# A change to a kernel

A Trainium2 kernel in raw Bass. Each change is traced through the code before it is run; then its result is given, and at the end why.

## The inputs

From the reference program:

~~~python
kernel_name = 'mk_conv_preact_d2_conv_nchw128_r4_6f4025'
_drawn_inputs = setup_inputs
def setup_inputs(seed: int=0):
    np.random.seed(seed)
    _w = jnp.asarray
    def _rec_inputs():
        import jax
        import jax.numpy as jnp
        _gk = jax.random.key(seed)
        x = -7.109e-05 + 0.9999 * jax.random.normal(jax.random.fold_in(_gk, 1), (8, 32, 64, 64), jnp.float32)
        return x
    x = _rec_inputs()
    def _L0_conv_setup():
        import jax, jax.numpy as jnp
        import numpy as np
        B, CIN, COUT, NH, M1, M2, H, W = (8, 32, 32, 1, 32, 32, 64, 64)
        HC = COUT // NH
        key = jax.random.key(seed)
        k1, k2, k3 = jax.random.split(key, 3)
        x = jax.random.normal(k1, (B, CIN, H, W), jnp.float32)
        scales = jnp.asarray(0.01 * 2.0 ** np.arange(NH), jnp.float32)
        weight = jax.random.normal(k2, (NH, HC, HC, M1, M2), jnp.float32) * scales[:, None, None, None, None]
        fc_w = jax.random.normal(k3, (COUT, CIN), jnp.float32) * np.float32(np.sqrt(2.0 / (CIN + COUT)))
        fc_b = jnp.zeros((COUT,), jnp.float32)
        return {'x': x, 'weight': weight, 'fc_w': fc_w, 'fc_b': fc_b}
    _L0_conv_all = _L0_conv_setup()
    _L0_conv_in = {k: v for k, v in _L0_conv_all.items() if k in ('weight', 'fc_w', 'fc_b')}
    del _L0_conv_all
    def _L1_conv_setup():
        import jax, jax.numpy as jnp
        from jax import lax
        import numpy as np
        B, CIN, COUT, H, W = (16, 32, 32, 32, 32)
        K_NUM, KH, KW = (16, 3, 3)
        key = jax.random.key(seed)
        k1, k2, k3 = jax.random.split(key, 3)
        x = jax.random.normal(k1, (B, CIN, H, W), dtype=jnp.float32)
        dft_weight = jax.random.normal(k2, (K_NUM, COUT, CIN, KH, KW, 2), dtype=jnp.float32) * 0.1
        ksm_w = jax.random.normal(k3, (K_NUM, CIN), dtype=jnp.float32) * 0.05
        bias = jnp.zeros((COUT,), dtype=jnp.float32)
        fbm_scale = jnp.ones((1, COUT, 1, 1), dtype=jnp.float32)
        return {'x': x, 'dft_weight': dft_weight, 'ksm_w': ksm_w, 'bias': bias, 'fbm_scale': fbm_scale}
    _L1_conv_all = _L1_conv_setup()
    _L1_conv_in = {k: v for k, v in _L1_conv_all.items() if k in ('dft_weight', 'ksm_w', 'bias', 'fbm_scale')}
    del _L1_conv_all
    return {'x': x, 'L0_conv_weight': _L0_conv_in['weight'], 'L0_conv_fc_w': _L0_conv_in['fc_w'], 'L0_conv_fc_b': _L0_conv_in['fc_b'], 'L1_conv_dft_weight': _L1_conv_in['dft_weight'], 'L1_conv_ksm_w': _L1_conv_in['ksm_w'], 'L1_conv_bias': _L1_conv_in['bias'], 'L1_conv_fbm_scale': _L1_conv_in['fbm_scale']}
def setup_inputs(seed=0):
    import zlib
    import numpy as np
    out = dict(_drawn_inputs(seed))
    spreads = {'L0_conv_fc_b': (0.0, 0.1), 'L1_conv_bias': (0.0, 0.1), 'L1_conv_fbm_scale': (1.0, 0.2)}
    factors = {}
    for name, (base, spread) in spreads.items():
        noise = np.random.default_rng([zlib.crc32(name.encode()), seed]).standard_normal(out[name].shape)
        drawn = base * np.exp(spread * noise) if base else spread * noise
        out[name] = jnp.asarray(drawn.astype(out[name].dtype))
    for name, factor in factors.items():
        out[name] = (out[name] * factor).astype(out[name].dtype)
    return out
~~~

## The kernel

This version passes the check below. Parts that the changes do not touch are left out, as marked.

~~~python
from contextlib import ExitStack
import numpy as np
import concourse.bass as bass
from concourse import mybir
F32 = mybir.dt.float32
ALU = mybir.AluOpType
ACT = mybir.ActivationFunctionType
AX_X = mybir.AxisListType.X
B, C, H, W = 8, 32, 64, 64
M1 = 32
NPIX = H * W
EPS = 1e-5
K_NUM = 16
CLIP = 10.0
SLOTS = 3
WP = W + 2
UB = 16
SIN60 = float(np.sqrt(3.0) / 2)
CONSTS = ["fwd_h", "fwd_w", "pick", "inv_re", "inv_im", "inv_w", "mean_c", "eye", "spread"]
EPS1 = 128 * CONSTS.index("pick") + 96
LATE = 128 * CONSTS.index("inv_re")
MASK4 = 128 * len(CONSTS)
MASKK = MASK4 + 4
NCONST = MASKK + 4
TAP_N = 9 * 32 + 1
DFT_READ = 12
P_FC, P_KSM, P_FCB, P_BIAS, P_SCALE, P_SCALE_ROW = 0, 32, 48, 49, 50, 51
NPARAM = P_SCALE_ROW + 32
def constants():
    th = 2 * np.pi / H
    m = np.arange(M1)
    h = np.arange(H)
    out = np.zeros((128, NCONST), np.float64)
    def put(name, a):
        k = 128 * CONSTS.index(name)
        out[:, k:k + 128] = a.reshape(128, 128)
    a = np.zeros((2, H, 2, 2, 8, 4))
    for p in range(2):
        for mg in range(4):
            t = th * np.outer(h, 8 * mg + np.arange(8))
            a[p, :, 0, p, :, mg] = np.cos(t)
            a[p, :, 1, p, :, mg] = -np.sin(t)
    put("fwd_h", a)
    t = th * np.outer(h, m)
    a = np.zeros((2, W, 2, 2, M1))
    a[0, :, 0, 0], a[0, :, 0, 1] = np.cos(t), -np.sin(t)
    a[1, :, 0, 0], a[1, :, 0, 1] = np.sin(t), np.cos(t)
    put("fwd_w", a)
    for name, (fr, fi) in (("inv_re", (np.cos, lambda t: -np.sin(t))), ("inv_im", (np.sin, np.cos))):
        a = np.zeros((2, 8, 4, 2, 2, H))
        for x in range(2):
            for ml in range(8):
                for mg in range(4):
                    t = th * (8 * mg + ml) * h
                    a[x, ml, mg, 0, x] = fr(t)
                    a[x, ml, mg, 1, x] = fi(t)
        put(name, a)
    a = np.zeros((2, 2, M1, 2, W))
    weight = np.where(m == 0, 1.0, 2.0)[:, None] / NPIX
    for y in range(2):
        a[0, y, :, y] = weight * np.cos(th * np.outer(m, h))
        a[1, y, :, y] = -weight * np.sin(th * np.outer(m, h))
    put("inv_w", a)
    put("mean_c", np.tile(np.eye(32), (4, 4)) / NPIX)
    put("eye", np.tile(np.eye(32), (4, 4)))
    a = np.zeros((128, 4, 32))
    for k in range(K_NUM):
        a[k, k % 4] = 1
        out[k, MASKK + k // 4] = 1
    put("spread", a)
    for j in range(4):
        out[32 * j:32 * j + 32, MASK4 + j] = 1
    a = np.zeros((4, 32, 128))
    for c in range(32):
        a[:, c, [c, 32 + c, 64 + 2 * (c // 2), 65 + 2 * (c // 2)]] = 1 / NPIX
    put("pick", a)
    out[:, EPS1] = EPS
    return out.astype(np.float32)
def spectral_then_attention_conv(nc, x, w_modes, dft_w, params, consts, out):
    with ExitStack() as ctx:
        def sb(name, n):
            return ctx.enter_context(nc.sbuf_tensor(name, [128, n], F32))
        def sem(name):
            return ctx.enter_context(nc.semaphore(name))
        cst = sb("cst", NCONST)
        prm = sb("prm", NPARAM)
        x_buf = sb("x_buf", 4 * C * W)
        t_buf = sb("t_buf", 8192)
        y_buf = sb("y_buf", B * UB * WP)
        w_buf = sb("w_buf", B * (UB + 1) * WP)
        bd_buf = sb("bd_buf", 4096)
        q_buf = sb("q_buf", 4096)
        sq_trash, att_diag = q_buf[:, 0:2048], q_buf[:, 2048:2560]
        r_buf = sb("r_buf", 4096)
        taps = sb("taps", 4 * TAP_N)
        conv_w = [sb(f"conv_w{r}", B * 3 * 32) for r in range(2)]
        fc_diag = sb("fc_diag", 128)
        row_sq = sb("row_sq", 8 * 16)[:].rearrange("p (s c q) -> p s c q", s=4, q=2)
        stat1 = sb("stat1", 8 * 7)
        ones_re, ones_par, picked = sb("ones_re", 128), sb("ones_par", 128), sb("picked", 96)
        bconst = sb("bconst", 2)
        kern = sb("kern", 3 * 288 + 32)
        st2 = sb("st2", 160)
        def const(name):
            k = 128 * CONSTS.index(name)
            return cst[:, k:k + 128]
        mask4 = cst[:, MASK4:MASK4 + 4]
        eye32 = const("eye")[:, 0:32]
        xh = x_buf[:].rearrange("p (s c q w) -> p s c q w", s=4, c=16, q=2)
        xr = x_buf[:].rearrange("p (b u w) -> p b u w", b=B, u=UB)
        t_rows = t_buf[:].rearrange("p (g x h c) -> p g x h c", g=2, x=2, c=C)
        dft_sb = t_buf[:, 0:2304]
        dft_v = bd_buf[:, 0:2304].rearrange("p (r u v k) -> p r u v k", r=2, u=3, v=3)
        dft_t = bd_buf[:, 2304:2304 + 4 * 384].rearrange("p (t n) -> p t n", t=4)
        y_rows = y_buf[:, 0:8192].rearrange("p (b f c) -> p b f c", b=B, c=C)
        xa = y_buf[:].rearrange("p (b u w) -> p b u w", b=B, u=UB)
        xb = w_buf[:].rearrange("p (b u w) -> p b u w", b=B, u=UB + 1)
        modes = w_buf[:, 0:8192].rearrange("p (ml n xo) -> p ml n xo", xo=64, ml=4)
        bd = [t.rearrange("p (g x n b r) -> p g x n b r", n=M1, x=2, b=B, g=4)
              for t in (bd_buf[:], r_buf[:], x_buf[:, 0:4096], x_buf[:, 4096:8192])]
        zn = [t_buf[:, at:at + 512].rearrange("p (n b r) -> p n b r", n=M1, b=B) for at in (2304, 2816)]
        ost = bd_buf[:, 0:2048].rearrange("p (s n) -> p s n", s=2)
        def x_part(k):
            return xh[:, k // 2, 8 * (k % 2):8 * (k % 2) + 8]
        def x_squares(k):
            at = 1024 * (k % 2)
            return q_buf[:, at:at + 1024].rearrange("p (c q w) -> p c q w", q=2, w=W)
        mixed = q_buf[:].rearrange("p (nl b ml g) -> p nl b ml g", nl=8, b=B, ml=8)
        r_modes = r_buf[:].rearrange("p (g o y n) -> p g o y n", g=2, y=2, o=32)
        tap_n = taps[:].rearrange("p (k n) -> p k n", k=4)
        tap = tap_n[:, :, 0:288].rearrange("p k (t i) -> p k t i", t=9)
        cw = [t[:].rearrange("p (b k o) -> p b k o", b=B, k=3) for t in conv_w]
        mean1, var1, std1, rstd1, dc1, tmp1, msq1 = (stat1[:, 8 * k:8 * k + 8] for k in range(7))
        part = st2[:, 0:32].rearrange("p (g s b h) -> p g s b h", g=2, s=2, b=4)
        avg = st2[:, 32:48].rearrange("p (g s b) -> p g s b", g=2, s=2)
        names = ["rowsum", "var", "std", "rstd", "pool", "mdiag", "rdiag", "btot", "t", "centred", "const"]
        g2 = {k: st2[:, 48 + 8 * i:56 + 8 * i].rearrange("p (g b) -> p g b", g=2) for i, k in enumerate(names)}
        rd1, rsum = st2[:, 136:137], st2[:, 137:138]
        soft = sb("soft", 2 * 32)
        scale_row = prm[:, P_SCALE_ROW:P_SCALE_ROW + 32]
        scale_in = sb("scale_in", 32)
        slot = [ctx.enter_context(nc.psum_tensor(f"slot{i}", [128, 1024], F32)) for i in range(SLOTS)]
        small = ctx.enter_context(nc.psum_tensor("small", [128, 512], F32))
        aggp = ctx.enter_context(nc.psum_tensor("aggp", [128, 512], F32))
        stat_bank = aggp, small
        fwd_h_in = sem("fwd_h_in"); cst_in = sem("cst_in"); prm_in = sem("prm_in")
        fwd_w_in = sem("fwd_w_in")
        xh_in = [sem(f"xh_in{k}") for k in range(16)]
# ... lines 149 to 152 left out
        stored = [sem(f"stored{k}") for k in range(2)]
        f1_done = sem("f1_done"); stat_done = sem("stat_done"); f2_done = sem("f2_done")
        mix_done = sem("mix_done"); fc_done = sem("fc_done"); i1_done = sem("i1_done")
        i2_done = sem("i2_done"); sum_done = sem("sum_done"); logits_done = sem("logits_done")
        spread_done = sem("spread_done"); agg_done = sem("agg_done")
        conv_done = sem("conv_done"); bias_done = sem("bias_done")
        sq_ready = sem("sq_ready"); y_act = sem("y_act"); std_ready = sem("std_ready")
        mixed_ready = sem("mixed_ready"); r_act = sem("r_act"); t_act = sem("t_act")
        sq2_ready = sem("sq2_ready"); std2_ready = sem("std2_ready"); exp_ready = sem("exp_ready")
        w1_ready = sem("w1_ready"); out_act = sem("out_act")
        y_dve = sem("y_dve"); sq_used = sem("sq_used"); mixed_dve = sem("mixed_dve")
        var_ready = sem("var_ready"); bd_ready = sem("bd_ready"); fcd_ready = sem("fcd_ready")
        r_dve = sem("r_dve"); t_dve = sem("t_dve"); xa_ready = sem("xa_ready"); out_dve = sem("out_dve")
# ... lines 166 to 170 left out
        dve = sem("dve_done")
        ones_ready = sem("ones_ready"); stat_read = sem("stat_read"); zn_ready = sem("zn_ready"); bd_act = sem("bd_act")
        bd_zero = sem("bd_zero"); w_zero = sem("w_zero"); pool = sem("pool_done"); taps_ready = sem("taps_ready")
        users = [("f2", 0), ("f2", 1)] + [("f1", k) for k in range(8)] + [("f2", 2)]
        users += [("mix", k) for k in range(4)]
        users += [("fc", k) for k in range(4)]
        users += [("i1", k) for k in range(5)] + [("i2", k) for k in range(4)]
        users += [("i1", k) for k in range(5, 8)] + [("i2", k) for k in range(4, 8)]
        users += [("conv", b) for b in range(B)]
        slot_of = {}
        for u in users:
            slot_of[u] = len(slot_of) % SLOTS
        slot_of.update({("f1", k): 2 for k in range(8)})
        slot_of.update({("f2", k): k for k in range(3)})
        slot_of.update({("mix", k): k % 3 for k in range(4)})
        first = users.index(("fc", 0))
        slot_of.update({u: (slot_of["f2", 2] + n) % SLOTS for n, u in enumerate(users[first:])})
        freed = {"f1": lambda k: [(y_act, k + 1), (y_dve, k + 1)],
                 "f2": lambda k: [(bd_ready, 2 * (k + 1))],
                 "mix": lambda k: [(mixed_dve, 2 * k + 2)] if k < 3 else [(mixed_ready, 1), (mixed_dve, 7)],
                 "fc": lambda k: [(r_act, 2 * (k + 1)), (r_dve, 2 * (k + 1))],
                 "i1": lambda k: [(t_act, k + 1), (t_dve, k + 1)],
                 "i2": lambda k: [(xa_ready, 2 * (k + 1))],
                 "conv": lambda k: [(out_act, k + 1), (out_dve, k + 1)]}
        def take_slot(pe, user):
            before = [u for u in users[:users.index(user)] if slot_of[u] == slot_of[user]]
            if before:
                stage, k = before[-1]
                for s, v in freed[stage](k):
                    pe.wait_ge(s, v)
            return slot[slot_of[user]]
        def f2_bank(k, xx):
            if k == 3:
                return (aggp, small)[xx][:]
            return slot[slot_of["f2", k]][:, 512 * xx:512 * xx + 512]
        def mixed_part(ml, xx):
            ps = slot[slot_of["mix", ml]][:, 512 * xx:512 * xx + 512]
            return mixed[:, :, :, 4 * xx + ml, :], ps.rearrange("p (nl b g) -> p nl b g", nl=8, b=B)
        def turned(k, half, g):
            dst = r_modes[:, g].rearrange("p o y (nq nl) -> p y nq o nl", nq=4)[:, :, :, :, 2 * k + half]
            c0 = 512 * half + 256 * g
            return dst, slot[slot_of["fc", k]][:, c0:c0 + 256].rearrange("p (y q o) -> p y q o", y=2, q=4)
        def columns(k, side):
            g, c0 = k // 4, 8 * (k % 4)
            return (t_rows[:, g, :, :, c0 + 4 * side:c0 + 4 * side + 4],
                    slot[slot_of["i1", k]][:, 512 * side:512 * side + 512].rearrange("p (c x h) -> p x h c", c=4, x=2))
        def y_part(k, q):
            s, c0 = k // 2, 16 * (k % 2)
            return (y_rows[:, 2 * s + q, :, c0:c0 + 16],
                    slot[slot_of["f1", k]][:, 512 * q:512 * q + 512].rearrange("p (c f) -> p f c", c=16))
        def load_rows(eng, k, q):
            b, c0 = 2 * (k // 2) + q, 16 * (k % 2)
            eng.dma_start(x_part(k)[:, :, q, :], x[b, c0:c0 + 16].rearrange("(c x) h w -> (x h) c w", x=2)
                          ).then_inc(xh_in[2 * k + q], 16)
        block = ctx.enter_context(nc.Block())
        @block.sync
        def _(sp):
            sp.dma_start(cst[:, 0:128], consts[:, 0:128]).then_inc(fwd_h_in, 16)
            for k in range(8):
                for q in range(2):
                    load_rows(sp, k, q)
                if k == 1:
                    sp.dma_start(cst[:, 128:EPS1 + 1], consts[:, 128:EPS1 + 1]).then_inc(fwd_w_in, 16)
            for ml in range(4):
                sp.dma_start(modes[:, ml].rearrange("p n xo -> p (n xo)"), w_modes[:, ml]).then_inc(modes_in[ml], 16)
                if ml == 1:
                    sp.dma_start(cst[:, LATE:NCONST], consts[:, LATE:NCONST]).then_inc(cst_in, 16)
            sp.dma_start(dft_sb.rearrange("p (k n) -> p k n", k=4),
                         dft_w.rearrange("(kg kl) o i kh kw z -> (kl o) kg (i kh kw z)", kg=4)).then_inc(dft_in, 16)
            sp.dma_start(prm[:], params).then_inc(prm_in, 16)
            sp.wait_ge(f1_done, 16)
            sp.wait_ge(sq_ready, 9)
            for b in (0, 2, 1, 3, 4, 6, 5, 7):
                if b in (0, 4):
                    sp.wait_ge(mix_done, 6 if b == 0 else 8)
                for j in range(4):
                    sp.dma_start(xr[32 * j:32 * j + 32, b],
                                 x[b].rearrange("c (u j) w -> j c u w", j=4)[j]).then_inc(xr_in[2 * (b // 4) + b % 2], 16)
            for n, b in enumerate((0, 2, 1, 3, 4, 6, 5, 7)):
                sp.wait_ge(xa_ready, 4 * (n // 2 + 1))
                sp.dma_start(xb[0:64, b, 1:UB + 1, 1:W + 1], xa[64:128, b, :, 1:W + 1]).then_inc(xb_in[b], 16)
                sp.dma_start(xb[64:128, b, 0:UB, 1:W + 1], xa[0:64, b, :, 1:W + 1]).then_inc(xb_in[b], 16)
            for b in range(B):
                sp.wait_ge(out_act, b + 1)
                parts = 2 if b == B - 1 else 1
                for n in range(parts):
                    if n == parts - 1:
                        sp.wait_ge(out_dve, b + 1)
                    us = slice(UB // parts * n, UB // parts * (n + 1))
                    for j in range(4):
                        sp.dma_start(out[b].rearrange("c (u j) w -> j c u w", j=4)[j, :, us],
                                     ost[32 * j:32 * j + 32, b % 2].rearrange("c (u w) -> c u w", w=W)[:, us]
                                     ).then_inc(stored[b % 2], 16)
            sp.wait_ge(stored[0], 16 * 4 * (B // 2))
            sp.wait_ge(stored[1], 16 * 4 * (B // 2 + 1))
        @block.gpsimd
        def _(gp):
            for n, (ap, value) in enumerate(((ones_re[:], 0.0), (ones_re[0:64], 1.0), (ones_par[:], 0.0),
                                             (ones_par[0:64, 0:128:2], 1.0), (ones_par[64:128, 1:128:2], 1.0))):
                nc.gpsimd.memset(ap, value).then_inc(ones_ready, 1)
                gp.wait_ge(ones_ready, n + 1)
            nc.gpsimd.memset(bd_buf[:], 0.0).then_inc(bd_zero, 1)
            gp.wait_ge(bd_zero, 1)
            nc.gpsimd.memset(r_buf[:], 0.0).then_inc(bd_zero, 1)
            gp.wait_ge(bd_zero, 2)
            nc.gpsimd.memset(conv_w[0][96:128, :], 0.0).then_inc(w_zero, 1)
            gp.wait_ge(w_zero, 1)
            nc.gpsimd.memset(conv_w[1][0:32, :], 0.0).then_inc(w_zero, 1)
            gp.wait_ge(w_zero, 2)
            gp.wait_ge(f1_done, 16)
            gp.wait_ge(sq_ready, 9)
            gp.wait_ge(bd_ready, 1)
            nc.gpsimd.memset(x_buf[:, 0:4096], 0.0).then_inc(bd_zero, 1)
            gp.wait_ge(bd_zero, 3)
            nc.gpsimd.memset(x_buf[:, 4096:8192], 0.0).then_inc(bd_zero, 1)
            gp.wait_ge(bd_zero, 4)
            gp.wait_ge(dft_in, 16)
            gp.wait_ge(mix_done, 2)
            a = dft_sb.rearrange("p (k u v z) -> p z v u k", u=3, v=3, z=2)
            steps = 0
            def step(ins):
                nonlocal steps
                steps += 1
                ins.then_inc(pool, 1)
                gp.wait_ge(pool, steps)
            def tt(o, p, q, op):
                step(nc.gpsimd.tensor_tensor(o, p, q, op))
            def scaled(o, p, f):
                step(nc.gpsimd.tensor_scalar(o, p, f, None, ALU.mult))
            def n3(t):
                return dft_t[:, t, :].rearrange("p (u k) -> p u k", u=3)
            for z in range(2):
                tt(n3(z), a[:, z, 1], a[:, z, 2], ALU.add)
# ... lines 304 to 316 left out
            def row(kh):
                return tap[:, :, 3 * kh:3 * kh + 3, :].rearrange("p k t i -> p t k i")
            def by_kernel(t):
                return t.rearrange("p v (k i) -> p v k i", k=4)
            tt(n3(0), re[:, 1], re[:, 2], ALU.add)
            tt(n3(1), im[:, 1], im[:, 2], ALU.subtract)
# ... lines 323 to 330 left out
        def _(act):
            def copy_y(k):
                act.wait_ge(f1_done, 2 * k + 1)
                act.activation(*y_part(k, 0), ACT.Copy).then_inc(y_act, 1)
            def square_x(k, *qs):
                sq, src = x_squares(k), x_part(k)
                for q in qs:
                    act.wait_ge(xh_in[2 * k + q], 16)
                if len(qs) == 1:
                    sq, src = sq[:, :, qs[0]], src[:, :, qs[0]]
                if k >= 2:
                    act.wait_ge(sq_used, k - 1)
                act.activation(sq, src, ACT.Square).then_inc(sq_ready, 1)
# ... lines 344 to 349 left out
            act.wait_ge(var_ready, 1)
            act.activation(std1, var1, ACT.Sqrt, bias=cst[:, EPS1:EPS1 + 1]).then_inc(std_ready, 1)
            def blocks(n):
                k, xx = divmod(n, 2)
                act.wait_ge(zn_ready, n + 1)
                if k >= 2:
                    act.wait_ge(bd_zero, k + 1)
                for g in range(1, 4):
                    ps = slice(32 * g, 32 * g + 32)
                    ins = act.activation(bd[k][ps, g, xx], zn[n % 2][ps], ACT.Copy)
                ins.then_inc(bd_act, 1)
            act.wait_ge(bd_zero, 2)
# ... lines 362 to 369 left out
            def copy_t(k):
                act.wait_ge(i1_done, k + 1)
                if k == 0:
                    act.wait_ge(pool, DFT_READ)
                act.activation(*columns(k, 0), ACT.Copy).then_inc(t_act, 1)
            def squares(k, n):
                g, x, half = k // 4, (k // 2) % 2, k % 2
                act.wait_ge(xa_ready, 2 * k + 2)
                for y in range(2):
                    if n >= 1:
                        act.wait_ge(sq2_ready, 2 * n - 1 + y)
                    act.activation(sq_trash[:, 512 * y:512 * y + 512].rearrange("p (u w) -> p u w", u=8),
                                   xa[:, 4 * g + 2 * y + x, 8 * half:8 * half + 8, 1:W + 1], ACT.Square,
                                   accum_out=part[:, g, 1, 2 * y + x, half:half + 1]).then_inc(sq2_ready, 1)
            def finish_stats(g):
                act.wait_ge(var2_ready, g + 1)
                act.activation(g2["std"][:, g], g2["var"][:, g], ACT.Sqrt).then_inc(std2_ready, 1)
            def softmax(g):
                z = soft[0:K_NUM, 32 * g:32 * g + 32]
                act.wait_ge(logits_done, g + 1)
                act.activation(z[:, 0:4], small[0:K_NUM, 64:68], ACT.Exp, scale=-1.0 / NPIX).then_inc(exp_ready, 1)
                act.wait_ge(sigmoid_ready, g + 1)
                act.activation(z[:, 12:16], z[:, 8:12], ACT.Exp).then_inc(exp_ready, 1)
            def weights(g):
                act.wait_ge(kern_ready, g + 1)
                kt = kern[:, 576:864]
                for i in range(4):
                    for kh in range(3):
                        j = kh + 1
                        act.activation(conv_w[1][32 * j:32 * j + 32, 96 * (4 * g + i):96 * (4 * g + i) + 96],
                                       kt[32 * i:32 * i + 32, 96 * kh:96 * kh + 96], ACT.Copy).then_inc(w1_ready, 1)
            def out_copy(b):
                act.wait_ge(conv_done, 2 * b + 1)
                if b % 4 == 0:
                    act.wait_ge(bias_ready, b // 4 + 1)
                if b >= 2:
                    act.wait_ge(stored[b % 2], 64 * (b // 2))
                act.activation(ost[:, b % 2, 0:512], slot[slot_of["conv", b]][:, 0:512], ACT.Identity,
                               bias=g2["btot"][:, b // 4, b % 4:b % 4 + 1]).then_inc(out_act, 1)
# ... lines 409 to 429 left out
        def _(v):
            done = 0
            def chain(ins):
                nonlocal done
                done += 1
                ins.then_inc(dve, 1)
                v.wait_ge(dve, done)
            def copy_y(k):
                v.wait_ge(f1_done, 2 * k + 2)
                nc.vector.tensor_copy(*y_part(k, 1)).then_inc(y_dve, 1)
            def sum_squares(k, q=None):
                sq, dst = x_squares(k), row_sq[:, k // 2, 8 * (k % 2):8 * (k % 2) + 8]
                if q is not None:
                    sq, dst = sq[:, :, q], dst[:, :, q]
                v.wait_ge(sq_ready, k + 1 + (q or 0))
                nc.vector.tensor_reduce(dst, sq, AX_X, ALU.add).then_inc(sq_used, 1)
            def pick(s):
                v.wait_ge(stat_done, s + 1)
                nc.vector.tensor_tensor(picked[:], stat_bank[s % 2][:, 0:96], const("pick")[:, 0:96],
                                        ALU.mult).then_inc(stat_read, 1)
                v.wait_ge(stat_read, s + 1)
                nc.vector.tensor_reduce(msq1[:, 2 * s:2 * s + 2], picked[:, 64:96].rearrange("p (c q) -> p q c", q=2),
                                        AX_X, ALU.add)
                chain(nc.vector.tensor_reduce(mean1[:, 2 * s:2 * s + 2], picked[:, 0:64].rearrange("p (b c) -> p b c", b=2),
                                              AX_X, ALU.add))
# ... lines 455 to 498 left out
            for ml in range(4):
                for xx in range(2):
                    if (ml, xx) != (3, 0):
                        v.wait_ge(mix_done, 2 * ml + xx + 1)
                        nc.vector.tensor_copy(*mixed_part(ml, xx)).then_inc(mixed_dve, 1)
            for k in range(4):
                v.wait_ge(fc_done, 2 * k + 2)
                for g in range(2):
                    nc.vector.tensor_copy(*turned(k, 1, g)).then_inc(r_dve, 1)
            def copy_t(k):
                v.wait_ge(i1_done, k + 1 if k < 7 else 9)
                if k == 0:
                    v.wait_ge(pool, DFT_READ)
                nc.vector.tensor_copy(*columns(k, 1)).then_inc(t_dve, 1)
            def add_x(k):
                g, x, half = k // 4, (k // 2) % 2, k % 2
                v.wait_ge(i2_done, k + 1)
                ps = slot[slot_of["i2", k]][:].rearrange("p (u y w) -> p u y w", u=8, y=2)
                for y in range(2):
                    b = 4 * g + 2 * y + x
                    us = slice(8 * half, 8 * half + 8)
                    nc.vector.scalar_tensor_tensor(
                        out=xa[:, b, us, 1:W + 1], in0=ps[:, :, y, :], scalar=mean1[:, b:b + 1],
                        in1=xr[:, b, us, :], op0=ALU.subtract, op1=ALU.add,
                        accum_out=part[:, g, 0, 2 * y + x, half:half + 1]).then_inc(xa_ready, 1)
            def bcast(ap, *shape):
                whole = list(ap.shape) + list(shape)
                for _ in shape:
                    ap = ap.unsqueeze(len(ap.shape))
                return ap.broadcast_to(whole)
            def row_sums(g):
                v.wait_ge(xa_ready, 8 * (g + 1))
                chain(nc.vector.tensor_reduce(g2["rowsum"][:, g], part[:, g, 0], AX_X, ALU.add))
            def variance(g):
                mean, msq = avg[:, g, 0], avg[:, g, 1]
                v.wait_ge(sum_done, g + 1)
                chain(nc.vector.tensor_reduce(avg[:, g], small[:, 32:48].rearrange("p (s b h) -> p s b h", s=2, b=4),
                                              AX_X, ALU.add))
                chain(nc.vector.tensor_tensor(g2["t"][:, g], mean, mean, ALU.mult))
                nc.vector.scalar_tensor_tensor(out=g2["var"][:, g], in0=msq, scalar=EPS, in1=g2["t"][:, g],
                                               op0=ALU.add, op1=ALU.subtract).then_inc(var2_ready, 1)
            def pooled(g):
                chain(nc.vector.scalar_tensor_tensor(out=g2["centred"][:, g], in0=avg[:, g, 0], scalar=-float(NPIX // 4),
                                                     in1=g2["rowsum"][:, g], op0=ALU.mult, op1=ALU.add))
                v.wait_ge(std2_ready, g + 1)
                chain(nc.vector.reciprocal(g2["rstd"][:, g], g2["std"][:, g]))
                nc.vector.tensor_tensor(g2["pool"][:, g], g2["centred"][:, g], g2["rstd"][:, g], ALU.mult).then_inc(pool_ready, 1)
            def scales(g):
                nc.vector.tensor_tensor(g2["mdiag"][:, g], avg[:, g, 0], mask4, ALU.mult).then_inc(mdiag_ready, 1)
                chain(nc.vector.tensor_tensor(g2["rdiag"][:, g], g2["rstd"][:, g], mask4, ALU.mult))
                chain(nc.vector.tensor_reduce(rd1, g2["rdiag"][:, g], AX_X, ALU.add))
                chain(nc.vector.scalar_tensor_tensor(out=g2["const"][:, g], in0=mean1[:, 4 * g:4 * g + 4],
                                                     scalar=bconst[:, 0:1], in1=avg[:, g, 0], op0=ALU.add, op1=ALU.add))
                chain(nc.vector.tensor_scalar(scale_in[:], scale_row, rd1, None, ALU.mult))
            def sigmoid(g):
                z = soft[0:K_NUM, 32 * g:32 * g + 32]
                v.wait_ge(exp_ready, 2 * g + 1)
                chain(nc.vector.tensor_scalar(z[:, 4:8], z[:, 0:4], 1.0, None, ALU.add))
                nc.vector.reciprocal(z[:, 8:12], z[:, 4:8]).then_inc(sigmoid_ready, 1)
            def by_group(g):
                z = soft[0:K_NUM, 32 * g:32 * g + 32]
                v.wait_ge(exp_ready, 2 * g + 2)
                nc.vector.tensor_tensor(z[:, 16:32].rearrange("p (k b) -> p k b", k=4),
                                        z[:, 12:16].unsqueeze(1).broadcast_to([K_NUM, 4, 4]),
                                        cst[0:K_NUM, MASKK:MASKK + 4].unsqueeze(2).broadcast_to([K_NUM, 4, 4]),
                                        ALU.mult).then_inc(num_ready, 1)
            def attention(g):
                v.wait_ge(spread_done, g + 1)
                nc.vector.tensor_tensor(
                    att_diag.rearrange("p (k b o) -> p k b o", b=4, k=4),
                    small[:, 128:144].rearrange("p (k b) -> p k b", k=4).unsqueeze(3).broadcast_to([128, 4, 4, 32]),
                    eye32.unsqueeze(1).unsqueeze(1).broadcast_to([128, 4, 4, 32]), ALU.mult).then_inc(att_ready, 1)
# ... lines 571 to 590 left out
            def pads(g):
                bs = slice(4 * g, 4 * g + 4)
                mean = avg[:, g, 0]
                nc.vector.tensor_copy(xa[:, bs, :, 0:WP:WP - 1], bcast(mean, UB, 2))
                nc.vector.tensor_copy(xb[:, bs, :, 0:WP:WP - 1], bcast(mean, UB + 1, 2))
                nc.vector.tensor_copy(xb[0:64, bs, 0, 1:W + 1], bcast(mean[0:64], W))
                nc.vector.tensor_copy(xb[64:128, bs, UB, 1:W + 1], bcast(mean[64:128], W)).then_inc(pads_ready, 1)
            def bias_total(g):
                v.wait_ge(bias_done, g + 1)
                nc.vector.tensor_tensor(g2["btot"][:, g], g2["const"][:, g], small[:, 160:164],
                                        ALU.subtract).then_inc(bias_ready, 1)
            def out_copy(b):
                v.wait_ge(conv_done, 2 * b + 2)
                if b % 4 == 0:
                    v.wait_ge(bias_ready, b // 4 + 1)
                if b >= 2:
                    v.wait_ge(stored[b % 2], 64 * (b // 2))
                nc.vector.tensor_scalar(ost[:, b % 2, 512:1024], slot[slot_of["conv", b]][:, 512:1024],
                                        g2["btot"][:, b // 4, b % 4:b % 4 + 1], None, ALU.add).then_inc(out_dve, 1)
            for k in range(5):
# ... lines 611 to 633 left out
            bias_total(0)
            variance(1)
            pooled(1)
            scales(1)
            pads(1)
            out_copy(0)
            sigmoid(1)
            by_group(1)
            attention(1)
            out_copy(1)
            kernels(1)
            out_copy(2)
            bias_total(1)
            for b in range(3, B):
                out_copy(b)
        @block.tensor
        def _(pe):
            def f1(k):
                ps = slot[slot_of["f1", k]]
                for q in range(2):
                    pe.wait_ge(xh_in[2 * k + q], 16)
                    if k:
                        pe.wait_ge((y_act, y_dve)[q], k)
                    for i in range(8):
                        col = 512 * q + 64 * i
                        for ri in range(2):
                            last = pe.matmul(ps[64 * ri:64 * ri + 64, col:col + 64], x_part(k)[:, i, q, :],
                                             const("fwd_h")[:, 64 * ri:64 * ri + 64], start=True, stop=True)
                    last.then_inc(f1_done, 1)
            def sums(s):
                pe.wait_ge(y_act, 2 * s + 2)
                pe.wait_ge(y_dve, 2 * s + 2)
                if s >= 2:
                    pe.wait_ge(stat_read, s - 1)
                pe.matmul(stat_bank[s % 2][:, 0:64], ones_re[:], y_rows[:, 2 * s:2 * s + 2, 0, :], start=True, stop=True)
                pe.wait_ge(sq_used, 2 * s + 2 if s < 3 else 9)
                pe.matmul(stat_bank[s % 2][:, 64:96], ones_par[:], row_sq[:, s].rearrange("p c q -> p (c q)"),
                          start=True, stop=True).then_inc(stat_done, 1)
            def f2_part(k, xx, s):
                ps = f2_bank(k, xx)
                ml = 4 * xx + k
                for b in (2 * s, 2 * s + 1):
                    col = 64 * b
                    for h in range(2):
                        f = 4 * ml + 2 * h
                        last = pe.matmul(ps[64 * h:64 * h + 64, col:col + 64],
                                         y_rows[:, b, f:f + 2, :].rearrange("w g c -> w (g c)"), const("fwd_w")[:, 0:64],
                                         start=True, stop=True)
                if s == 3:
                    last.then_inc(f2_done, 1)
            def f2(k):
                if k == 2:
                    take_slot(pe, ("f2", k))
                for xx in range(2):
                    if k == 3:
                        pe.wait_ge(stat_read, 3 + xx)
                    for s in range(4):
                        f2_part(k, xx, s)
            def pair(k, s):
                f2_part(k, 0, s)
                f2_part(k, 1, s)
            def mix(ml):
                ps = take_slot(pe, ("mix", ml))
                pe.wait_ge(bd_ready, 2 * (ml + 1))
                pe.wait_ge(bd_act, 2 * (ml + 1))
                pe.wait_ge(modes_in[ml], 16)
                for xx in range(2):
                    for nl in range(8):
                        col = 512 * xx + 64 * nl
                        for nq in range(4):
                            n = 8 * nq + nl
                            last = pe.matmul(ps[32 * nq:32 * nq + 32, col:col + 64], modes[:, ml, n, 32 * xx:32 * xx + 32],
                                             bd[ml][:, :, xx, n].rearrange("p g b r -> p b g r"), start=True, stop=True)
                    last.then_inc(mix_done, 1)
            def fc(k):
                ps = take_slot(pe, ("fc", k))
                for half in range(2):
                    for bb in range(4):
                        last = pe.matmul(ps[:, 512 * half + 128 * bb:512 * half + 128 * bb + 128],
                                         mixed[:, 2 * k + half, 2 * bb:2 * bb + 2].rearrange("p b m g -> p (b m g)"),
                                         fc_diag[:], start=True, stop=True)
                    last.then_inc(fc_done, 1)
            def i1(k):
                ps = take_slot(pe, ("i1", k))
                g, c0 = k // 4, 8 * (k % 4)
                for i in range(8):
                    for ri, matrix in ((0, "inv_re"), (1, "inv_im")):
                        last = pe.matmul(ps[64 * ri:64 * ri + 64, 128 * i:128 * i + 128],
                                         r_modes[:, g, c0 + i].rearrange("p y n -> p (y n)"), const(matrix),
                                         start=True, stop=True)
                    if k == 7 and i == 3:
                        last.then_inc(i1_done, 1)
                last.then_inc(i1_done, 1)
            def i2(k, bank):
                ps = take_slot(pe, ("i2", k)) if bank == 0 else slot[slot_of["i2", k]]
                g, x, u0 = k // 4, (k // 2) % 2, 8 * (k % 2)
                for u in range(4 * bank, 4 * bank + 4):
                    h = 4 * (u0 + u)
                    last = pe.matmul(ps[:, 128 * u:128 * u + 128],
                                     t_rows[:, g, x, h:h + 4, :].rearrange("p j c -> p (j c)"), const("inv_w"),
                                     start=True, stop=True)
                if bank == 1:
                    last.then_inc(i2_done, 1)
            def sum_rows(g):
                pe.wait_ge(xa_ready, 8 * (g + 1))
                pe.wait_ge(sq2_ready, 8 * (g + 1))
                if g:
                    pe.wait_ge(bias_ready, g)
                pe.matmul(small[:, 32:48], const("mean_c"), part[:, g].rearrange("p s b h -> p (s b h)"),
                          start=True, stop=True).then_inc(sum_done, 1)
            def logits(g):
                pe.wait_ge(pool_ready, g + 1)
                pe.matmul(small[0:K_NUM, 64:68], prm[:, P_KSM:P_KSM + K_NUM], g2["pool"][:, g], start=True,
                          stop=True).then_inc(logits_done, 1)
            def spread(g):
                pe.wait_ge(num_ready, g + 1)
                pe.matmul(small[:, 128:144], const("spread")[0:K_NUM], soft[0:K_NUM, 32 * g + 16:32 * g + 32],
                          start=True, stop=True).then_inc(spread_done, 1)
            def aggregate(g):
                pe.wait_ge(att_ready, g + 1)
                if g == 0:
                    pe.wait_ge(taps_ready, 1)
                for kg in range(4):
                    last = pe.matmul(aggp[:, 0:TAP_N], att_diag[:, 128 * kg:128 * kg + 128], tap_n[:, kg],
                                     start=(kg == 0), stop=(kg == 3))
                last.then_inc(agg_done, 1)
            def mean_through_kernels(g):
                pe.wait_ge(ksum_ready, g + 1)
                pe.wait_ge(mdiag_ready, g + 1)
                for j in range(4):
                    last = pe.matmul(small[32 * j:32 * j + 32, 160:164], kern[:, 864:896], g2["mdiag"][:, g],
                                     start=True, stop=True)
                last.then_inc(bias_done, 1)
            def conv(b, half):
                if half == 0:
                    g = b // 4
                    if b % 4 == 0:
                        pe.wait_ge(w_zero, 2)
                        pe.wait_ge(pads_ready, g + 1)
                    pe.wait_ge(w0_ready, 3 * (b + 1))
                    pe.wait_ge(w1_ready, 3 * (b + 1))
                    pe.wait_ge(xb_in[b], 32)
                    take_slot(pe, ("conv", b))
                ps = slot[slot_of["conv", b]]
                u0 = 8 * half
                for kw in range(3):
                    for j, (r, src, u) in enumerate(((1, xb, u0), (0, xa, u0), (1, xa, u0), (0, xb, u0 + 1))):
                        last = pe.matmul(ps[32 * j:32 * j + 32, 512 * half:512 * half + 512], cw[r][:, b, kw, :],
                                         src[:, b, u:u + 8, kw:kw + W], start=(kw == 0), stop=(kw == 2))
                last.then_inc(conv_done, 1)
            pe.wait_ge(fwd_h_in, 16)
            for k in range(3):
                f1(k)
            pe.wait_ge(fwd_w_in, 16)
            pe.wait_ge(ones_ready, 5)
            sums(0)
            pair(0, 0)
            f1(3)
            f1(4)
            sums(1)
            pair(0, 1)
            f1(5)
            f1(6)
            sums(2)
            pair(0, 2)
            f1(7)
            for s in range(3):
                pair(1, s)
            sums(3)
            pair(0, 3)
            pair(1, 3)
            f2(2)
            f2(3)
            for ml in range(4):
                mix(ml)
            pe.wait_ge(fcd_ready, 1)
            for k in range(4):
                if k == 0:
                    pe.wait_ge(mixed_ready, 1)
                    pe.wait_ge(mixed_dve, 7)
                    pe.wait_ge(cst_in, 16)
                fc(k)
            pe.wait_ge(r_act, 7)
            pe.wait_ge(r_dve, 7)
            for k in range(4):
                i1(k)
            pe.wait_ge(r_act, 8)
            pe.wait_ge(r_dve, 8)
            i1(4)
            pe.wait_ge(t_act, 4)
            pe.wait_ge(t_dve, 4)
            for k in range(4):
# ... lines 826 to 836 left out
            i2(5, 0)
            spread(0)
            i2(5, 1)
            aggregate(0)
# ... lines 841 to 849 left out
            conv(1, 1)
            spread(1)
            conv(2, 0)
            aggregate(1)
# ... lines 854 to 860 left out
_OUT = (B, C, H, W)
def kernel(**inputs):
    import concourse.bacc as bacc
    from concourse.bass_utils import run_bass_kernel_spmd as run
    def array(name):
        return np.ascontiguousarray(np.asarray(inputs[name]))
    scale = array("L1_conv_fbm_scale").reshape(C)
    params = np.concatenate([array("L0_conv_fc_w").T, array("L1_conv_ksm_w").T, array("L0_conv_fc_b").reshape(C, 1),
                             array("L1_conv_bias").reshape(C, 1), scale.reshape(C, 1), np.tile(scale, (C, 1))], axis=1)
    modes = array("L0_conv_weight")[0].reshape(C, C, 4, 2, 4, M1).transpose(2, 0, 4, 5, 3, 1).reshape(128, 4, 2048)
    arrays = {"x": array("x"), "w_modes": np.ascontiguousarray(modes), "dft_w": array("L1_conv_dft_weight"),
              "params": np.tile(params, (4, 1)), "consts": constants()}
    nc = bacc.Bacc("TRN2", target_bir_lowering=False, num_devices=1)
    args = [nc.dram_tensor(n, a.shape, F32, kind="ExternalInput").ap() for n, a in arrays.items()]
    out = nc.dram_tensor("out", _OUT, F32, kind="ExternalOutput").ap()
    spectral_then_attention_conv(nc, *args, out)
    r = run(nc, [arrays], core_ids=[0])
    return r.results[0]["out"]
~~~

## The check

Each version is built for the chip and then run in the instruction-level simulator with its race detector on. The run must end, and the outputs must be finite and agree with the reference within bounds. A version can fail by a data race, a semaphore race, a deadlock, NaN or inf, wrong values, a read of memory that it has not written, or a refusal by the build. The simulator fills memory that was never written with NaN and refuses most reads of bytes that still belong to an earlier tile.

## Change 1, to the kernel above

~~~diff
--- before.py
+++ after.py
@@ -16,7 +16,7 @@
 WP = W + 2
 UB = 16
 SIN60 = float(np.sqrt(3.0) / 2)
-CONSTS = ["fwd_h", "fwd_w", "pick", "inv_re", "inv_im", "inv_w", "mean_c", "eye", "spread"]
+CONSTS = ["fwd_h", "fwd_re", "fwd_im", "pick", "inv_re", "inv_im", "inv_w", "mean_c", "eye", "spread"]
 EPS1 = 128 * CONSTS.index("pick") + 96
 LATE = 128 * CONSTS.index("inv_re")
 MASK4 = 128 * len(CONSTS)
@@ -35,17 +35,17 @@
         k = 128 * CONSTS.index(name)
         out[:, k:k + 128] = a.reshape(128, 128)
     a = np.zeros((2, H, 2, 2, 8, 4))
-    for p in range(2):
-        for mg in range(4):
-            t = th * np.outer(h, 8 * mg + np.arange(8))
-            a[p, :, 0, p, :, mg] = np.cos(t)
-            a[p, :, 1, p, :, mg] = -np.sin(t)
+    for mg in range(4):
+        t = th * np.outer(h, 8 * mg + np.arange(8))
+        a[:, :, 0, 0, :, mg] = np.cos(t)
+        a[:, :, 0, 1, :, mg] = -np.sin(t)
     put("fwd_h", a)
     t = th * np.outer(h, m)
-    a = np.zeros((2, W, 2, 2, M1))
-    a[0, :, 0, 0], a[0, :, 0, 1] = np.cos(t), -np.sin(t)
-    a[1, :, 0, 0], a[1, :, 0, 1] = np.sin(t), np.cos(t)
-    put("fwd_w", a)
+    for name, (fr, fi) in (("fwd_re", (np.cos, lambda t: -np.sin(t))), ("fwd_im", (np.sin, np.cos))):
+        a = np.zeros((2, W, 2, 2, M1))
+        for q in range(2):
+            a[q, :, q, 0], a[q, :, q, 1] = fr(t), fi(t)
+        put(name, a)
     for name, (fr, fi) in (("inv_re", (np.cos, lambda t: -np.sin(t))), ("inv_im", (np.sin, np.cos))):
         a = np.zeros((2, 8, 4, 2, 2, H))
         for x in range(2):
@@ -97,7 +97,7 @@
         fc_diag = sb("fc_diag", 128)
         row_sq = sb("row_sq", 8 * 16)[:].rearrange("p (s c q) -> p s c q", s=4, q=2)
         stat1 = sb("stat1", 8 * 7)
-        ones_re, ones_par, picked = sb("ones_re", 128), sb("ones_par", 128), sb("picked", 96)
+        ones, ones_par, picked = sb("ones", 128), sb("ones_par", 128), sb("picked", 96)
         bconst = sb("bconst", 2)
         kern = sb("kern", 3 * 288 + 32)
         st2 = sb("st2", 160)
@@ -112,7 +112,7 @@
         dft_sb = t_buf[:, 0:2304]
         dft_v = bd_buf[:, 0:2304].rearrange("p (r u v k) -> p r u v k", r=2, u=3, v=3)
         dft_t = bd_buf[:, 2304:2304 + 4 * 384].rearrange("p (t n) -> p t n", t=4)
-        y_rows = y_buf[:, 0:8192].rearrange("p (b f c) -> p b f c", b=B, c=C)
+        y_rows = y_buf[:, 0:8192].rearrange("p (s f c) -> p s f c", s=4, c=C)
         xa = y_buf[:].rearrange("p (b u w) -> p b u w", b=B, u=UB)
         xb = w_buf[:].rearrange("p (b u w) -> p b u w", b=B, u=UB + 1)
         modes = w_buf[:, 0:8192].rearrange("p (ml n xo) -> p ml n xo", xo=64, ml=4)
@@ -214,10 +214,10 @@
             g, c0 = k // 4, 8 * (k % 4)
             return (t_rows[:, g, :, :, c0 + 4 * side:c0 + 4 * side + 4],
                     slot[slot_of["i1", k]][:, 512 * side:512 * side + 512].rearrange("p (c x h) -> p x h c", c=4, x=2))
-        def y_part(k, q):
-            s, c0 = k // 2, 16 * (k % 2)
-            return (y_rows[:, 2 * s + q, :, c0:c0 + 16],
-                    slot[slot_of["f1", k]][:, 512 * q:512 * q + 512].rearrange("p (c f) -> p f c", c=16))
+        def y_part(k, half):
+            c0 = 16 * (k % 2) + 8 * half
+            return (y_rows[:, k // 2, :, c0:c0 + 8],
+                    slot[slot_of["f1", k]][:, 512 * half:512 * half + 512].rearrange("p (c f) -> p f c", c=8))
         def load_rows(eng, k, q):
             b, c0 = 2 * (k // 2) + q, 16 * (k % 2)
             eng.dma_start(x_part(k)[:, :, q, :], x[b, c0:c0 + 16].rearrange("(c x) h w -> (x h) c w", x=2)
@@ -225,7 +225,7 @@
         block = ctx.enter_context(nc.Block())
         @block.sync
         def _(sp):
-            sp.dma_start(cst[:, 0:128], consts[:, 0:128]).then_inc(fwd_h_in, 16)
+            sp.dma_start(cst[:, 0:64], consts[:, 0:64]).then_inc(fwd_h_in, 16)
             for k in range(8):
                 for q in range(2):
                     load_rows(sp, k, q)
@@ -265,8 +265,8 @@
             sp.wait_ge(stored[1], 16 * 4 * (B // 2 + 1))
         @block.gpsimd
         def _(gp):
-            for n, (ap, value) in enumerate(((ones_re[:], 0.0), (ones_re[0:64], 1.0), (ones_par[:], 0.0),
-                                             (ones_par[0:64, 0:128:2], 1.0), (ones_par[64:128, 1:128:2], 1.0))):
+            for n, (ap, value) in enumerate(((ones[:], 1.0), (ones_par[:], 0.0), (ones_par[0:64, 0:128:2], 1.0),
+                                             (ones_par[64:128, 1:128:2], 1.0))):
                 nc.gpsimd.memset(ap, value).then_inc(ones_ready, 1)
                 gp.wait_ge(ones_ready, n + 1)
             nc.gpsimd.memset(bd_buf[:], 0.0).then_inc(bd_zero, 1)
@@ -652,33 +652,34 @@
                 ps = slot[slot_of["f1", k]]
                 for q in range(2):
                     pe.wait_ge(xh_in[2 * k + q], 16)
+                for half in range(2):
                     if k:
-                        pe.wait_ge((y_act, y_dve)[q], k)
-                    for i in range(8):
-                        col = 512 * q + 64 * i
-                        for ri in range(2):
-                            last = pe.matmul(ps[64 * ri:64 * ri + 64, col:col + 64], x_part(k)[:, i, q, :],
-                                             const("fwd_h")[:, 64 * ri:64 * ri + 64], start=True, stop=True)
+                        pe.wait_ge((y_act, y_dve)[half], k)
+                    for i in range(4 * half, 4 * half + 4):
+                        for parity in range(2):
+                            col, rows = 128 * i + 64 * parity, slice(64 * parity, 64 * parity + 64)
+                            for q in range(2):
+                                last = pe.matmul(ps[64 * q:64 * q + 64, col:col + 64], x_part(k)[rows, i, q, :],
+                                                 const("fwd_h")[rows, 0:64], start=True, stop=True)
                     last.then_inc(f1_done, 1)
             def sums(s):
                 pe.wait_ge(y_act, 2 * s + 2)
                 pe.wait_ge(y_dve, 2 * s + 2)
                 if s >= 2:
                     pe.wait_ge(stat_read, s - 1)
-                pe.matmul(stat_bank[s % 2][:, 0:64], ones_re[:], y_rows[:, 2 * s:2 * s + 2, 0, :], start=True, stop=True)
+                for q in range(2):
+                    rows = slice(64 * q, 64 * q + 64)
+                    pe.matmul(stat_bank[s % 2][:, 32 * q:32 * q + 32], ones[rows], y_rows[rows, s, 0, :], start=True, stop=True)
                 pe.wait_ge(sq_used, 2 * s + 2 if s < 3 else 9)
                 pe.matmul(stat_bank[s % 2][:, 64:96], ones_par[:], row_sq[:, s].rearrange("p c q -> p (c q)"),
                           start=True, stop=True).then_inc(stat_done, 1)
             def f2_part(k, xx, s):
                 ps = f2_bank(k, xx)
                 ml = 4 * xx + k
-                for b in (2 * s, 2 * s + 1):
-                    col = 64 * b
-                    for h in range(2):
-                        f = 4 * ml + 2 * h
-                        last = pe.matmul(ps[64 * h:64 * h + 64, col:col + 64],
-                                         y_rows[:, b, f:f + 2, :].rearrange("w g c -> w (g c)"), const("fwd_w")[:, 0:64],
-                                         start=True, stop=True)
+                for ri, matrix in enumerate(("fwd_re", "fwd_im")):
+                    f = 32 * ri + 4 * ml
+                    last = pe.matmul(ps[:, 128 * s:128 * s + 128], y_rows[:, s, f:f + 4, :].rearrange("w g c -> w (g c)"),
+                                     const(matrix), start=(ri == 0), stop=(ri == 1))
                 if s == 3:
                     last.then_inc(f2_done, 1)
             def f2(k):
@@ -785,23 +786,15 @@
             for k in range(3):
                 f1(k)
             pe.wait_ge(fwd_w_in, 16)
-            pe.wait_ge(ones_ready, 5)
-            sums(0)
-            pair(0, 0)
-            f1(3)
-            f1(4)
-            sums(1)
-            pair(0, 1)
-            f1(5)
-            f1(6)
-            sums(2)
-            pair(0, 2)
-            f1(7)
-            for s in range(3):
+            pe.wait_ge(ones_ready, 4)
+            for s in range(4):
+                if s:
+                    f1(2 * s + 1)
+                if s in (1, 2):
+                    f1(2 * s + 2)
+                sums(s)
+                pair(0, s)
                 pair(1, s)
-            sums(3)
-            pair(0, 3)
-            pair(1, 3)
             f2(2)
             f2(3)
             for ml in range(4):
~~~

### Trace

1. The diff, hunk by hunk:
- `CONSTS`: `fwd_w` becomes `fwd_re`, `fwd_im`. Later offsets, `EPS1`, `LATE`, `MASK4`, `NCONST` move by 128.
- `constants()`: `fwd_h` is filled in columns 0:64 for both parities. `fwd_re`/`fwd_im` are block diagonal over the image of a pair.
- `ones_re` is replaced by `ones`, same size.
- `y_rows` goes from (b 8, f 32, c 32) to (s 4, f 64, c 32), over the same 8192 columns.
- `y_part` splits a PSUM slot by channel half instead of by image.
- The first DMA carries `cst[:, 0:64]`.
- GpSimd does four memsets instead of five.
- `f1`, `sums`, `f2_part`: new tensor operands into slot 2, `aggp`/`small`, and slots 0 and 1.
- Tensor order: a loop over `s`, with `ones_ready` awaited at 4.

2. Constants. Offsets are `fwd_h` 0, `fwd_re` 128, `fwd_im` 256, `pick` 384, so `EPS1` = 480 and `LATE` = 512. The DMA `cst[:, 128:EPS1 + 1]` brings 128..480: both new matrices, the used 96 columns of `pick`, and the EPS column. The late DMA brings 512 onward. Is an unwritten column read? Columns 64:128 are no longer loaded, but the printed reader is `const("fwd_h")[rows, 0:64]`. Columns 481:511 belong to the unused end of `pick`. This closes. The wait `fwd_w_in` 16 stands before the first `sums` and `pair`.

3. Space. Columns: 1288 + 83 + 8192 + 8192 + 8448 + 8976 + 3·4096 + 1156 + 1536 + 128 + 128 + 56 + 352 + 2 + 896 + 160 + 64 + 32 = 51977. That is 207908 bytes against about 208 KiB, which leaves about 4,900 bytes. Padding of 23 tensors to 32 bytes costs less than 1 KiB. It fits on the printed allocations.

4. `f1` values. Rows of `x_part` are (parity, h). For i=0, parity=0, q=0: K is rows 0:64, M is 64 values of w, output partitions 0:64, columns 0:64. For i=3, parity=1, q=1: rows 64:128, output partitions 64:128, columns 448:512. For i=7, parity=1 the columns end at 1024. The column is 64·(2i+parity), and channel 2i+parity is what `"(c x) h w -> (x h) c w"` loaded. The 64 columns are 32 cosines then 32 minus sines, with index 4·ml+mg. `y_part` with c=8, f=64 puts channel 16·(k%2)+8·half+local in place. Values hold.

5. `f1` counts. Each half ends with `last.then_inc(f1_done, 1)`: 1, 2 for k=0, 9, 10 for k=4, and 15, 16 for k=7. ScalarE waits `2 * k + 1` and reads half 0. VectorE waits `2 * k + 2` and reads half 1. Reuse of slot 2 waits `(y_act, y_dve)[half]` at k. The two halves are separate 2 KiB banks, so a copy out of one does not collide with writes to the other. Cross-engine order closes.

6. `f1` on the array. Consecutive matmuls in one half are:
- parity 0, q 0: rows 0:64, partitions 0:64
- parity 0, q 1: rows 0:64, partitions 64:128
- parity 1, q 0: rows 64:128, partitions 0:64
- parity 1, q 1: rows 64:128, partitions 64:128

The removed code used all 128 rows in each matmul and split only the output partitions, i.e. column tiles. The new code has two row tiles. The question: may the first and third be in the array together, both writing one bank and the same two quadrants? They have disjoint row groups, which the Trainium skill's TensorE page describes as the case where small matmuls run concurrently, starting a few ns apart. It also says that matmuls start and end in program order, but that does not keep two of them from writing at the same time. The skill's PSUM page states that different row tiles cannot access the same bank at the same time, that software must synchronise them, and that two such writes into one bank × quadrant raise the collision error at 4 or more columns per matmul. Here each writes 64 columns. No wait stands between parity 0 and parity 1. The only waits are before each half. The disjoint columns do not help, because a collision goes by bank × quadrant. The suspicion stays open and becomes a finding: a PSUM bank conflict in `f1(0)`.

7. `sums`. For q=0 the operand is `ones[0:64]`, `y_rows[0:64, s, 0, :]`, output partitions 0:128, columns 0:32 of `stat_bank`. For q=1 it is rows 64:128, the same 128 partitions, columns 32:64. These are again two row tiles into one bank and all four quadrants, back to back with no wait. The same finding applies in `aggp` and `small`. The arithmetic is right: f=0 is the cosine at mode 0, and the sum over w gives the image total on every partition, in the (b c) order that `picked[:, 0:64]` expects. Reuse waits `stat_read` at s-1, and the bank alternates, so that closes.

8. `f2_part`. The stationary operand `y_rows[:, s, f:f+4, :]` is 128 contiguous columns, f = 4·ml for real and 32 + 4·ml for imaginary. Last trip: xx=1, k=3 gives ml=7, f=60, ending at 64. Output column 128·s + 64·q + 32·ri' + m equals 64·b + the old index, and output partition is 32·mg + c as before. Re' = Re·cos + Im·sin and Im' = −Re·sin + Im·cos agree with `(np.cos, -sin)` and `(np.sin, np.cos)`. Could the accumulation lose its first half? `start=(ri == 0)` clears the bank's bits, and the next matmul on the same bank is the pair's second, so it adds. Earlier groups in the bank are finished. K is 128 in both, so there are no row tiles. This closes.

9. Order. s=0: `sums(0)` needs `y_act` 2, after `f1(1)`. s=1: `f1(3)`, `f1(4)`, then `sums(1)` at 4. s=2: `f1(5)`, `f1(6)`. s=3: `f1(7)`, then `sums(3)` at 8. `pair(1, s)` writes slot 1, which nobody used before. `f2(2)` takes slot 2 after `y_act` 8 and `y_dve` 8. `f2(3)` waits `stat_read` 3 and 4. `f2_done` keeps its order: `pair(0,3)`, `pair(1,3)`, `f2(2)`, `f2(3)`. No cycle shows. Parts of the ScalarE and VectorE order are left out and are not guessed at.

10. Memsets. `ones` is written 1.0 over all rows before step 1 of `ones_ready`, and `ones_par` by steps 2 to 4. The tensor wait of 4 covers all. This closes.

11. Weighing. Values, counts, constants and space all close. What remains is the removal of full-height contraction: `f1` and `sums` now write one bank × quadrant from row tiles at 0 and 64 with nothing between. It is met first in `f1(0)`. Whether the detector counts two matmuls on one queue as a conflict is the uncertain part. If it does not, the numbers come out right. The forecast is a PSUM bank conflict.

Verdict before the run: it fails with a data race (chance of passing: 45 in 100).

### Result

The version failed with a data race.

~~~text
PsumBankConflict: PSUM bank conflict (core 0): PE WRITE(slot2) and the earlier PE WRITE(slot2) both use PSUM bank 4, partitions 0-31, and nothing orders them: the earlier instruction is PE instruction #1 and engine PE is only synchronized with PE instructions through #0. PSUM collision: two Tensor Engine matmuls from different row tiles (stationary operands at SBUF partitions 0 and 64, tiling mode 64x64) write the same PSUM bank quadrant (partitions 0-63 and 0-63) without ordering. The PE array runs different row tiles of one tiling mode concurrently; on trn2 this is NRT error 1004 (PSUM_COLLISION) at 4 or more fp32 columns per matmul and silently wrong sums at 1-2 columns.
Prior Instruction I-827 :  PE Matmult wait:S[xh_in1]>=16 out=[dt.float32@slot2_set:[[1024, 64], [1, 64]]] in=[dt.float32@cst_set:[[1288, 64], [1, 64]], dt.float32@x_buf_set:[[8192, 64], [1, 64]]] start_tensor_calc=True stop_tensor_calc=True tile_size=(64, 64) tile_position=(0, 0) 
Current Instruction I-829 :  PE Matmult out=[dt.float32@slot2_set+64:[[1024, 64], [1, 64]]] in=[dt.float32@cst_set+82432:[[1288, 64], [1, 64]], dt.float32@x_buf_set+524288:[[8192, 64], [1, 64]]] start_tensor_calc=True stop_tensor_calc=True tile_size=(64, 64) tile_position=(64, 0) 
~~~

## Trying a fix

Step 6 already found this fault. Instructions I-827 and I-829 are `f1(0)` at parity 0 and 1 with q 0: stationary rows 0 and 64, both writing `slot2`, bank 4, partitions 0-63. Step 7 names the same slip in `sums`, so the patch gives both full-height contraction.

~~~diff
--- before.py
+++ after.py
@@ -38,6 +38,7 @@
     for mg in range(4):
         t = th * np.outer(h, 8 * mg + np.arange(8))
-        a[:, :, 0, 0, :, mg] = np.cos(t)
-        a[:, :, 0, 1, :, mg] = -np.sin(t)
+        for p in range(2):
+            a[p, :, p, 0, :, mg] = np.cos(t)
+            a[p, :, p, 1, :, mg] = -np.sin(t)
     put("fwd_h", a)
     t = th * np.outer(h, m)
@@ -98,5 +99,5 @@
         row_sq = sb("row_sq", 8 * 16)[:].rearrange("p (s c q) -> p s c q", s=4, q=2)
         stat1 = sb("stat1", 8 * 7)
-        ones, ones_par, picked = sb("ones", 128), sb("ones_par", 128), sb("picked", 96)
+        ones, ones_par, picked = sb("ones", 256), sb("ones_par", 128), sb("picked", 96)
         bconst = sb("bconst", 2)
         kern = sb("kern", 3 * 288 + 32)
@@ -226,5 +227,5 @@
         @block.sync
         def _(sp):
-            sp.dma_start(cst[:, 0:64], consts[:, 0:64]).then_inc(fwd_h_in, 16)
+            sp.dma_start(cst[:, 0:128], consts[:, 0:128]).then_inc(fwd_h_in, 16)
             for k in range(8):
                 for q in range(2):
@@ -266,5 +267,6 @@
         @block.gpsimd
         def _(gp):
-            for n, (ap, value) in enumerate(((ones[:], 1.0), (ones_par[:], 0.0), (ones_par[0:64, 0:128:2], 1.0),
+            for n, (ap, value) in enumerate(((ones[:], 0.0), (ones[0:64, 0:128], 1.0), (ones[64:128, 128:256], 1.0),
+                                             (ones_par[:], 0.0), (ones_par[0:64, 0:128:2], 1.0),
                                              (ones_par[64:128, 1:128:2], 1.0))):
                 nc.gpsimd.memset(ap, value).then_inc(ones_ready, 1)
@@ -657,9 +659,7 @@
                         pe.wait_ge((y_act, y_dve)[half], k)
                     for i in range(4 * half, 4 * half + 4):
-                        for parity in range(2):
-                            col, rows = 128 * i + 64 * parity, slice(64 * parity, 64 * parity + 64)
-                            for q in range(2):
-                                last = pe.matmul(ps[64 * q:64 * q + 64, col:col + 64], x_part(k)[rows, i, q, :],
-                                                 const("fwd_h")[rows, 0:64], start=True, stop=True)
+                        for q in range(2):
+                            last = pe.matmul(ps[64 * q:64 * q + 64, 128 * i:128 * i + 128], x_part(k)[:, i, q, :],
+                                             const("fwd_h"), start=True, stop=True)
                     last.then_inc(f1_done, 1)
             def sums(s):
@@ -669,6 +669,6 @@
                     pe.wait_ge(stat_read, s - 1)
                 for q in range(2):
-                    rows = slice(64 * q, 64 * q + 64)
-                    pe.matmul(stat_bank[s % 2][:, 32 * q:32 * q + 32], ones[rows], y_rows[rows, s, 0, :], start=True, stop=True)
+                    pe.matmul(stat_bank[s % 2][:, 32 * q:32 * q + 32], ones[:, 128 * q:128 * q + 128],
+                              y_rows[:, s, 0, :], start=True, stop=True)
                 pe.wait_ge(sq_used, 2 * s + 2 if s < 3 else 9)
                 pe.matmul(stat_bank[s % 2][:, 64:96], ones_par[:], row_sq[:, s].rearrange("p c q -> p (c q)"),
@@ -787,5 +787,5 @@
                 f1(k)
             pe.wait_ge(fwd_w_in, 16)
-            pe.wait_ge(ones_ready, 4)
+            pe.wait_ge(ones_ready, 6)
             for s in range(4):
                 if s:
~~~

Every matmul of `f1` and `sums` now contracts 128 rows, so no row tiles remain; `f1` keeps only column tiles at 0 and 64. The block-diagonal `fwd_h` yields parity, then 64 frequencies, the layout `y_part` reads. Six memsets match the wait of 6. `ones` adds 512 bytes to 207908, giving 208420 of about 208 KiB before padding. The remaining risk is left-out lines that use `fwd_h`, `ones` or the order of `pair(1, s)`; the printed values and counts agree. Chance of passing: 90 in 100.

The patched version passed the check.

The run confirms that full-height contraction in `f1` and `sums` clears the conflict, though the patched version was not run on a chip. The patch cures the fault; no run tested the `sums` hunk alone. It gives up the 64-row contraction and 64-column first load, keeping the pair layout and accumulating `f2_part`. "parity, then 64 frequencies" is wrong: each parity has 32 frequencies, as cosine and minus sine.

## Why change 1 failed

The Trainium skill's PSUM page decides the case: software must order writes from different row tiles into one bank × quadrant. Before the change, `f1` and `sums` contracted over all 128 rows, so they used no row tiles. On a chip, by that page, this pattern gives error 1004 at 4 or more fp32 columns, and each matmul of `f1` writes 64, each row-sliced one of `sums` 32. This kernel was not run on a chip.

The trace in hindsight. The forecast was right, and by the true cause. Step 6 decided it: it named the first and third matmuls of `f1(0)`. The space sum of step 3 recounts.

Step 11 left open whether the checker counts two matmuls on one queue; the message settles that it does for different row tiles. Step 7's second fault in `sums` was not reached by the failing run, and the patched version does not have it. Step 9 left the unprinted ScalarE and VectorE order open; the patched version keeps the new tensor order and passes, so no deadlock lay behind the first fault.

To carry over. When a matmul's contraction is split into row slices such as 0:64 and 64:128, check that matmuls of one tiling mode from different slices never write the same PSUM bank and quadrant without a wait or an explicit drain that orders them, even at disjoint columns. Program order on TensorE is not enough there.
